# A change to a kernel

A Trainium2 kernel in raw Bass. Each change is traced through the code before it is run; then its result is given, and at the end why.

## The inputs

From the reference program:

~~~python
kernel_name = 'mk_hybrid_d1_jaxref_r8_3c020f'
~~~

The reference program's inputs, by name, type and shape:

~~~text
L0_attn_a_hidden_states: float32 [4, 512, 128]
L0_attn_a_rms1_w: float32 [128]
L0_attn_a_rms2_w: float32 [128]
L0_attn_a_in_proj_w: float32 [128, 512]
L0_attn_a_conv_w: float32 [256, 1, 4]
L0_attn_a_conv_b: float32 [256]
L0_attn_a_x_proj_w: float32 [256, 96]
L0_attn_a_dt_proj_w: float32 [64, 256]
L0_attn_a_dt_proj_b: float32 [256]
L0_attn_a_A_log: float32 [256, 16]
L0_attn_a_D_skip: float32 [256]
L0_attn_a_out_proj_w: float32 [256, 128]
L0_attn_a_router_w: float32 [128, 8]
L0_attn_a_Wg: float32 [8, 128, 512]
L0_attn_a_Wu: float32 [8, 128, 512]
L0_attn_a_Wd: float32 [8, 512, 128]
L0_attn_b_W_dq: float32 [64, 128]
L0_attn_b_W_uq: float32 [128, 64]
L0_attn_b_W_dkv: float32 [64, 128]
L0_attn_b_W_uk: float32 [128, 64]
L0_attn_b_W_uv: float32 [128, 64]
L0_attn_b_W_o: float32 [128, 128]
L0_ffn_w_gate: int32 [384, 128]
L0_ffn_w_up: int32 [384, 128]
L0_ffn_w_down: int32 [128, 384]
~~~

## The kernel

This version passes the check below. Parts that the changes do not touch are left out, as marked.

~~~python
from contextlib import ExitStack
import concourse.bass as bass
# ... lines 3 to 8 stand in the diff
ACT = mybir.ActivationFunctionType
AX = mybir.AxisListType.X
P = 128
EPS = 1e-5
NEG = -1.0e38
class Chain:
    def __init__(self, eng, sem):
        self.eng, self.sem, self.n = eng, sem, 0
    def link(self, ins):
        self.n += 1
        ins.then_inc(self.sem, 1)
        self.eng.wait_ge(self.sem, self.n)
def build(nc, x_in, rms1_w, rms2_w, in_proj_w, conv_w, conv_b, x_proj_w, dt_proj_w, dt_proj_b,
          A_log, D_skip, out_proj_w, router_w, Wg, Wu, Wd, W_dq, W_uq, W_dkv, W_uk, W_uv, W_o,
          w_gate, w_up, w_down, out):
    NB, L, D = x_in.shape
    NT = NB * L // P
    TB = L // P
    DI = in_proj_w.shape[1] // 2
    CT = DI // P
# ... lines 29 to 31 left out
    NE, _, FF = Wg.shape
    FT = FF // P
    HID = w_gate.shape[0]
    HT = HID // P
    QL, KVL = W_dq.shape[0], W_dkv.shape[0]
    NH, HS = 16, D // 16
    HG = 4
    HB = 2
    HL = HB * L
# ... lines 41 to 46 left out
    with ctx:
        def sb(name, shape, dt=F32):
            return ctx.enter_context(nc.sbuf_tensor(name, shape, dt))
        def sem(name):
            return ctx.enter_context(nc.semaphore(name))
        ps = ctx.enter_context(nc.psum_tensor("ps", [P, 8, 512], F32))
        def bank(k, n=1):
            return ps[:, k, :] if n == 1 else ps[:, k:k + n, :]
# ... lines 55 to 57 left out
        xT = sb("xT", [P, 2, L])
        stats = sb("stats", [P, NT, 6])
        mv = sb("mv", [P, NT, 2])
        small = sb("small", [P, 4, NT])
        ident = sb("ident", [P, P])
        cmask = sb("cmask", [P, L])
# ... lines 64 to 66 left out
        moew = sb("moew", [P, 2, 3, FF])
# ... lines 68 to 70 left out
        mT = sb("mT", [P, D])
        vx = sb("vx", [P, D])
        w1c = sb("w1c", [P, 1])
        w2c = sb("w2c", [P, 1])
        rw = sb("rw", [P, NE])
        wtok = sb("wtok", [P, NT, NE])
        iota8 = sb("iota8", [P, NE])
        wqq = sb("wqq", [P, D])
        junk_r = sb("junk_r", [P, 2 * TB])
# ... lines 80 to 88 stand in the diff
                n *= s
            words = n if dt != BF16 else n // 2
            a = arena[:, at[0]:at[0] + words]
            at[0] += words
            assert at[0] <= ARENA, at[0]
            if dt != F32:
                a = a.bitcast(dt)
            names = " ".join(f"a{i}" for i in range(len(shape)))
            if len(shape) == 1:
                return a
            return a.rearrange(f"p ({names}) -> p {names}", **{f"a{i}": s for i, s in enumerate(shape)})
# ... lines 100 to 113 left out
        h2T = carve([NB, L])
# ... lines 115 to 121 left out
        bc3 = carve([HL], BF16)
        scan_from = at[0]
        v = carve([HB, CT, L])
        u = carve([HB, CT, L])
        bcr = carve([HB, L])
        bcm = carve([HB, L], BF16)
# ... lines 128 to 138 stand in the diff
        adq, auq, adkv, auk, auv, ao = (carve([P]) for _ in range(6))
        auqT, aoT, aqqT, akT, av = (carve([P]) for _ in range(5))
        at[0] = moe_from
        sg = carve([2, L])
        hh = carve([2, FT, L])
        moe_to = at[0]
# ... lines 145 to 167 stand in the diff
        s_aw = sem("attn_ffn_weights_loaded")
        s_out = sem("out_stored")
        s_dch = sem("dve_chain")
# ... lines 171 to 177 left out
        s_var = sem("variance_ready")
        s_rstd = sem("rstd_ready")
# ... lines 180 to 193 left out
        s_ones = sem("ones_placed")
        s_vv0 = sem("attn_buffers_cleared")
# ... lines 196 to 214 left out
        s_rx = sem("router_shifted")
        s_re = sem("router_exp")
        s_wt = sem("router_weights_ready")
        s_mw = [sem(f"expert_loaded{k}") for k in range(2)]
# ... lines 219 to 224 stand in the diff
        s_fx = sem("ffn_input_ready")
        s_fn = sem("ffn_normalised")
        s_ft = sem("ffn_transposed")
        s_fxT = sem("ffn_xT_ready")
        s_fg = sem("ffn_gate_done")
        s_fu = sem("ffn_up_done")
# ... lines 231 to 234 left out
        s_an = sem("attn_normalised")
        s_at = sem("attn_transposed")
        s_axT = sem("attn_xT_ready")
        s_aq = sem("attn_qk_done")
        s_av = sem("attn_v_done")
        s_qh = sem("first_part_ready")
# ... lines 241 to 246 stand in the diff
        s_m3 = sem("max_parts_ready")
        s_mt = sem("max_transposed")
        s_mr = sem("max_rows_ready")
        s_mp = [sem(f"max_rows_placed{b}") for b in range(NB)]
        s_s2 = sem("scores_k_major")
# ... lines 252 to 257 left out
        def wait(eng, s, n):
            if not isinstance(n, int) or n > 0:
                eng.wait_ge(s, n)
# ... lines 261 to 271 left out
        for e in range(CT):
            rows = x_proj_w[e * P:e * P + P, :]
# ... lines 274 to 277 left out
        def turn(rows, cols=P):
            turn.n += 1
            return ps[0:rows, (turn.n - 1) % 8, 0:cols]
        turn.n = 0
        prep = []
        for src, dst in ((0, wgT), (1, wuT), (2, None)):
# ... lines 284 to 288 left out
        prep += [(turn(QL), auq[:, 0:QL], ident[:], True, auqT[0:QL, :], 0),
                 (turn(P), ao[:, :], ident[:], True, aoT[:, :], 0),
                 (turn(P), adq[0:QL, :], auqT[0:QL, :], False, wqq[:], n0 + 1),
                 (turn(P), auqT[0:QL, :], adq[0:QL, :], False, aqqT[:, :], n0 + 1),
                 (turn(KVL), auk[:, 0:KVL], aqqT[:, :], False, akT[0:KVL, :], n0 + 4),
                 (turn(KVL), auv[:, 0:KVL], aoT[:, :], False, av[0:KVL, :], n0 + 2),
# ... lines 295 to 324 stand in the diff
                    parts[name](*args)
        @block.sync
        def _(sp):
            sp.sem_inc(s_dbx, 4)
            sp.sem_inc(s_scan, 4)
            sp.sem_inc(s_ys, 4)
            sp.sem_inc(s_hc, 2)
            sp.sem_inc(s_hm, 2)
            sp.sem_inc(s_dn, 8)
            sp.sem_inc(s_acc, 2)
            for b in range(NB):
                sp.dma_start(x[:, tiles(b), :], xd[b]).then_inc(s_x[b], 16)
# ... lines 337 to 342 left out
            ):
                sp.dma_start(dst, src).then_inc(s_aw, 16)
            with sp.Fori(0, NE // 2) as pair:
                e0 = pair * 2
                for k in range(2):
                    sp.wait_ge(s_dn, e0 * 4 + 4 * (k + 1))
                    e = e0 + k
                    for i, w in enumerate((Wg, Wu)):
                        sp.dma_start(moew[:, k, i, :],
# ... lines 352 to 377 stand in the diff
            sp.wait_ge(s_out, 16 * NB)
        @block.gpsimd
        def _(pool):
            G = nc.gpsimd
            ch = Chain(pool, s_pch)
            G.memset(ident[:], 0.0)
            G.memset(selr[:, :], 0.0)
# ... lines 385 to 389 left out
            G.affine_select(out=cmask[:, L - P:L], in_=cmask[:, L - P:L], compare_op=ALU.is_ge, fill=NEG,
                            base=0, pattern=[[-1, P]], channel_multiplier=1)
            G.affine_select(out=kmask[:], in_=kmask[:], compare_op=ALU.is_ge, fill=NEG,
                            base=0, pattern=[[1, P]], channel_multiplier=-1)
            G.iota(iota8[:], pattern=[[1, NE]], base=0, channel_multiplier=0,
                   allow_small_or_imprecise_dtypes=True)
            for q in range(3):
# ... lines 397 to 411 stand in the diff
                                    xc[:, :, c * L:c * L + L], ALU.mult).then_inc(s_dx, 1)
                pool.wait_ge(s_dx, HB * h + HB)
                with pool.Fori(0, NS // 2) as pair:
                    n0 = pair * 2
                    for k in range(2):
                        n = n0 + (h * NS + k)
                        pool.wait_ge(s_bs, n + 1)
                        for e in range(CT):
# ... lines 420 to 437 stand in the diff
                if b:
                    pool.wait_ge(s_qk[b - 1][w], 16 * 14)
                G.tensor_copy(qp[:, w, 1, :], qr[:, w, :]).then_inc(s_qp, 1)
                pool.wait_ge(s_qp, 2 * n + 1)
# ... lines 442 to 448 stand in the diff
                ch.link(G.tensor_copy(first, src))
# ... lines 450 to 460 stand in the diff
            ch = Chain(act, s_ach)
            for dst, src in loads:
                act.dma_start(dst, src).then_inc(s_w, 16)
            S.preload_act_table(ACT.Exp)
            act.wait_ge(s_w, 16 * len(loads))
            S.activation(aneg[:, :, :], aneg[:, :, :], ACT.Exp).then_inc(s_aexp, 1)
            act.wait_ge(s_aw, 16 * 9)
            S.copy(wflt[:, :, :], wint[:, :, :]).then_inc(s_wflt, 1)
            for h in range(HB):
                for c in range(HB):
                    b = HB * h + c
                    act.wait_ge(s_tr, b + 1)
                    S.activation(xT[:, c, :], bank(c), ACT.Copy, scale=w1c[:, 0:1]).then_inc(s_xT, 1)
                for c in range(HB):
                    b = HB * h + c
                    banks = ((2, 3, 4, 5), (6, 7, 0, 1))[c]
                    for e in range(CT):
                        act.wait_ge(s_ip, 4 * b + e + 1)
                        S.copy(xip[:, c, e, 4:4 + L], bank(banks[e])).then_inc(s_xi, 1)
                    for e in range(CT):
                        act.wait_ge(s_ip, 4 * b + 2 + e + 1)
                        S.activation(zs[:, e, c * L:c * L + L], bank(banks[2 + e]), ACT.Silu).then_inc(s_zs, 1)
# ... lines 483 to 488 left out
                for c in range(HB):
                    b = HB * h + c
                    act.wait_ge(s_pj, 2 * b + 1)
                    S.copy(dts[0:RK, c, :], ps[0:RK, (4, 0)[c], :]).then_inc(s_dts, 1)
                S.preload_act_table_set("natural_log_exp_and_others")
                for c in range(HB):
# ... lines 495 to 497 left out
                    S.activation(u[:, c, :, :], u[:, c, :, :], ACT.Ln, bias=1.0).then_inc(s_u, 1)
                act.wait_ge(s_dl, HB * h + HB)
                act.wait_ge(s_dx, HB * h + HB)
                with act.Fori(0, NS // 2) as pair:
                    n0 = pair * 2
                    for k in range(2):
# ... lines 504 to 506 left out
                        S.copy(bs[:, k, :].rearrange("p (c l) -> p c l", c=HB), bank(6, 2)).then_inc(s_bs, 1)
                        for e in range(CT):
                            act.wait_ge(s_scan, 2 * n + e + 1)
                            S.activation(dA[:, k, e, :].rearrange("p (c l) -> p c l", c=HB)[:, :, 1:L],
                                         delta[:, e, :].rearrange("p (c l) -> p c l", c=HB)[:, :, 1:L],
                                         ACT.Exp, scale=aneg[:, e, bass.ds(n0 + k, 1)]).then_inc(s_da, 1)
                for c in range(HB):
                    b = HB * h + c
                    act.wait_ge(s_tr2, b + 1)
                    S.activation(h2T[:, b, :], bank(6 + c), ACT.Copy, scale=w2c[:, 0:1]).then_inc(s_h2T, 1)
                act.wait_ge(s_rx, h + 1)
                S.activation(small_r(h), small_r(h), ACT.Exp).then_inc(s_re, 1)
            act.wait_ge(s_wt, HB)
            S.preload_act_table(ACT.Silu)
            with act.Fori(0, NE // 2) as pair:
                e0 = pair * 2
                for j in range(2 * NB):
                    for f in range(FT):
                        m = e0 * (NB * FT) + (j * FT + f)
                        act.wait_ge(s_g, m + 1)
                        act.wait_ge(s_hm, m + 1)
# ... lines 528 to 536 stand in the diff
                    act.wait_ge(s_qk[b - 1][w], 16 * 14)
                S.copy(qp[:, w, 0, :], bank(7)).then_inc(s_qh, 1)
            def vals(b):
                act.wait_ge(s_av, b + 1)
                S.copy(vv[:, b, :, :, 0:HS], bank(7).rearrange("p (t h d) -> p t h d", t=TB, d=HS)).then_inc(s_vv, 1)
            def place_max(b):
                act.wait_ge(s_mt, b + 1)
# ... lines 544 to 549 stand in the diff
                    wait(act, s_pv, c - 1)
                act.wait_ge(s_s2, 2 * c + q + 1)
                S.activation(pt[:, c % 2, 2 * q:2 * q + 2, kt * P:L], ps[:, 2 * q:2 * q + 2, kt * P:L],
                             ACT.Exp).then_inc(s_ex, 1)
            def outputs(c):
                if c % TB == TB - 1:
                    b, n = c // UNITS, c // TB
                    act.wait_ge(s_pv, c + 1)
                    wait(act, s_ott, b * TB)
# ... lines 559 to 578 stand in the diff
        def _(dve):
            V = nc.vector
            ch = Chain(dve, s_dch)
            count = {"var": 0}
            def moments(src, b, n=TB):
# ... lines 584 to 590 left out
            def power(n):
                count["var"] += 1
                n.then_inc(s_var, 1)
                dve.wait_ge(s_rstd, count["var"])
            def normalise(dst, src, t, rcol):
# ... lines 596 to 609 left out
            for n, (src, _, _, _, dst, _) in enumerate(prep):
# ... lines 611 to 616 left out
                else:
                    V.tensor_copy(dst, src).then_inc(s_wpc, 1)
            for h in range(HB):
                for c in range(HB):
                    b = HB * h + c
                    sl = slice(TB * b, TB * b + TB)
# ... lines 623 to 638 left out
                for c in range(HB):
                    b = HB * h + c
                    cs = slice(c * L, c * L + L)
                    src = ps[0:96, (5, 1)[c], :]
# ... lines 643 to 647 left out
                    V.tensor_tensor(bc3[64:96, cs], bcr[64:96, c, :], bcm[64:96, c, :],
                                    ALU.subtract).then_inc(s_bc3, 1)
# ... lines 650 to 657 left out
                for c in range(HB):
                    b = HB * h + c
                    dve.wait_ge(s_u, b + 1)
                    V.scalar_tensor_tensor(delta[:, :, c * L:c * L + L], v[:, c, :, :], 0.0, u[:, c, :, :],
                                           ALU.max, ALU.add).then_inc(s_dl, 1)
# ... lines 663 to 666 left out
                with dve.Fori(0, NS // 2) as pair:
                    n0 = pair * 2
                    for k in range(2):
                        n = n0 + (h * NS + k)
                        for e in range(CT):
# ... lines 672 to 674 left out
                            V.tensor_tensor_scan(hst[:, e, :], dA[:, k, e, :], dBx[:, k, e, :], 0.0,
                                                 ALU.mult, ALU.add).then_inc(s_scan, 1)
                        dve.wait_ge(s_cps, n + 1)
                        for e in range(CT):
                            dve.wait_ge(s_scan, 2 * n + e + 5)
                            dve.wait_ge(s_ys, 2 * n + e + 1)
                            V.tensor_tensor(hC[:, k, e, :].rearrange("p (c l) -> p c l", c=HB),
                                            hst[:, e, :].rearrange("p (c l) -> p c l", c=HB),
                                            bank(4, 2), ALU.mult).then_inc(s_hc, 1)
# ... lines 684 to 687 left out
                for c in range(HB):
                    b = HB * h + c
                    dve.wait_ge(s_op, b + 1)
                    V.tensor_tensor(r[:, tiles(b), :], bank(4 + c).rearrange("p (j d) -> p j d", j=TB),
                                    r[:, tiles(b), :], ALU.add).then_inc(s_r, 1)
                dve.wait_ge(s_r, HB * h + HB)
                sl = slice(2 * TB * h, 2 * TB * h + 2 * TB)
# ... lines 695 to 709 left out
                V.tensor_tensor(sc, lg, m8.unsqueeze(2).to_broadcast([P, NTH, NE]), ALU.subtract).then_inc(s_rx, 1)
# ... lines 711 to 719 left out
                ch.link(last)
                ch.link(V.tensor_copy(rmax[:, :, 0:2], ridx[:, :, 0:2]))
                io = iota8[:, :].unsqueeze(1).to_broadcast([P, NTH, NE])
                V.tensor_tensor(req[:, 0], io, rmax[:, :, 0:1].to_broadcast([P, NTH, NE]), ALU.is_equal)
                ch.link(V.tensor_tensor(req[:, 1], io, rmax[:, :, 1:2].to_broadcast([P, NTH, NE]), ALU.is_equal))
# ... lines 725 to 732 stand in the diff
                    dve.wait_ge(s_u2, m + 1)
                    if f == 0:
                        dve.wait_ge(s_dn, e0 * NB + j + 7)
                    V.tensor_tensor(hh[:, j % 2, f, :], sg[:, f % 2, :], bank(2 + f % 2), ALU.mult).then_inc(s_hm, 1)
                def add(j):
                    b = j % NB
                    dve.wait_ge(s_dn, e0 * NB + j + 9)
                    for t in range(TB):
                        last = V.scalar_tensor_tensor(r[:, TB * b + t, :], ps[:, 4 + j % 2, t * P:t * P + P],
                                                      wtok[:, TB * b + t, bass.ds(e0 + j // NB, 1)],
                                                      r[:, TB * b + t, :], ALU.mult, ALU.add)
                    last.then_inc(s_acc, 1)
                for j in range(2 * NB):
                    for f in range(FT):
# ... lines 747 to 759 stand in the diff
                last.then_inc(done, 1)
            def norm(b):
                if b < 2:
                    dve.wait_ge(s_ft, b + 3)
# ... lines 764 to 788 stand in the diff
                o = bank(7).rearrange("p (h w) -> p h w", w=32)
                V.reciprocal(rs[:, qt, :], o[:, :, HS]).then_inc(s_rs, 1)
                dve.wait_ge(s_rs, n)
# ... lines 792 to 798 stand in the diff
                        ch.link(V.tensor_tensor(x[:, tiles(b), :], x[:, tiles(b), :], r[:, tiles(b), :], ALU.add))
# ... lines 800 to 806 stand in the diff
                    dve.wait_ge(s_fu, m + 1)
                    if f == 0:
                        wait(dve, s_fd, p * NB + b - 1)
                    V.tensor_tensor(fhh[:, b % 2, f, :], fsg[:, m % 2, :], bank(2 + m % 2), ALU.mult).then_inc(s_fh, 1)
                def add(b):
                    q = p * NB + b
                    dve.wait_ge(s_fd, q + 1)
                    V.scalar_tensor_tensor(x[:, tiles(b), :], bank(4 + b % 2).rearrange("p (j d) -> p j d", j=TB),
                                           DQ * DQ, x[:, tiles(b), :], ALU.mult, ALU.add).then_inc(s_fa, 1)
                head(0)
                for b in range(NB):
                    if b + 1 < NB:
                        head(b + 1)
                    for f in range(HT):
                        hid(b, f)
# ... lines 822 to 828 stand in the diff
            attend(parts)
            ffn(1)
        @block.tensor
        def _(pe):
            T = nc.tensor
            def mm(o, l, rr, start=True, stop=True):
                return T.matmul(o, l, rr, start=start, stop=stop)
# ... lines 836 to 838 left out
            for n, (o, l, rr, turned, _, need) in enumerate(prep):
                wait(pe, s_wpc, max(need, n - 7))
                (T.transpose(o, l, rr) if turned else mm(o, l, rr)).then_inc(s_wp, 1)
            pe.wait_ge(s_wpc, NPREP)
            pe.wait_ge(s_dconst, 1)
            for h in range(HB):
                if h:
                    pe.wait_ge(s_rx, h)
# ... lines 847 to 853 left out
                for c in range(HB):
                    banks = ((2, 3, 4, 5), (6, 7, 0, 1))[c]
                    for m in range(4):
                        mm(bank(banks[m]), ipw[:, m * P:m * P + P], xT[:, c, :]).then_inc(s_ip, 1)
# ... lines 858 to 878 left out
                for c in range(HB):
                    b = HB * h + c
                    pe.wait_ge(s_dts, b + 1)
                    for e in range(CT):
                        mm(bank((2, 6)[c] + e), dtw[0:RK, e * P:e * P + P], dts[0:RK, c, :]).then_inc(s_dtp, 1)
# ... lines 884 to 907 left out
                for bk, r0, done in ((6, 0, s_bps), (4, NS, s_cps)):
                    for c in range(HB):
                        last = mm(bank(bk + c), sel[0:96, r0, :], bc3[0:96, c * L:c * L + L])
                    last.then_inc(done, 1)
# ... lines 912 to 931 left out
                for c in range(HB):
                    b = HB * h + c
                    pe.wait_ge(s_h2, b + 1)
                    for j in range(TB):
                        last = T.transpose(ps[:, 6 + c, j * P:j * P + P], nb[:, c, j, :], ident[:])
                    last.then_inc(s_tr2, 1)
                for c in range(HB):
                    b = HB * h + c
                    pe.wait_ge(s_h2T, b + 1)
                    for j in range(TB):
# ... lines 942 to 956 stand in the diff
                    pe.wait_ge(s_acc, e0 * NB + j + 1)
                    for t in range(TB):
                        for f in range(FT):
                            last = mm(ps[:, 4 + j % 2, t * P:t * P + P], hh[:, j % 2, f, t * P:t * P + P],
                                      moew[:, k, 2, f * P:f * P + P], start=(f == 0), stop=(f == FT - 1))
# ... lines 962 to 968 stand in the diff
                            down(j - 1)
                down(2 * NB - 1)
            pe.wait_ge(s_acc, 2 + NE * NB)
            bank7_read = [[(s_fxT, NB)]]
            def bank7(reader, count):
# ... lines 974 to 976 left out
            def turn(b):
                pe.wait_ge(s_an, b + 1)
                bank7((s_axT,), (b + 1,))
                for j in range(TB):
                    last = T.transpose(ps[:, 7, j * P:j * P + P], nb[:, b % 2, j, :], ident[:])
                last.then_inc(s_at, 1)
# ... lines 983 to 1006 stand in the diff
                for qt in range(TB):
                    last = T.transpose(max_rows[:, qt * P:qt * P + P],
                                       m3[:, b % 2, qt, :, :, :].rearrange("p r c j -> p (r c j)"), identb[:])
                last.then_inc(s_mt, 1)
            def scores(c, q):
                b, u, kt = c // UNITS, c // TB % 4, c % TB
                if c % UNITS == 0 and q == 0:
# ... lines 1014 to 1022 stand in the diff
            def values(c):
                b, u, kt = c // UNITS, c // TB % 4, c % TB
                pe.wait_ge(s_ex, 2 * c + 2)
                if kt == 0:
                    wait(pe, s_ot, c // TB)
                for g in range(4):
                    last = mm(ps[32 * g:32 * g + 32, 6, kt * P:L], vv[:, b, kt, 4 * u + g, :],
                              pt[:, c % 2, g, kt * P:L], start=(kt == 0), stop=(kt == TB - 1))
                last.then_inc(s_pv, 1)
            def finish(b, qt):
                pe.wait_ge(s_ot, 4 * (b + 1))
                bank7((s_ya,), (b * TB + qt + 1,))
                for u in range(4):
# ... lines 1036 to 1042 stand in the diff
                    pe.wait_ge(s_fn, q + 1)
                    wait(pe, s_fxT, q - 1)
                    for j in range(TB):
                        last = T.transpose(ps[:, 6 + b % 2, j * P:j * P + P], nb[:, b % 2, j, :], ident[:])
                    last.then_inc(s_ft, 1)
                def gate_up(b, f):
                    m = (p * NB + b) * HT + f
                    wait(pe, s_fh, m - 1)
                    mm(bank(m % 2), wgT[:, f * P:f * P + P], xT[:, b % 2, :]).then_inc(s_fg, 1)
                    mm(bank(2 + m % 2), wuT[:, f * P:f * P + P], xT[:, b % 2, :]).then_inc(s_fu, 1)
                def down(b):
                    q = p * NB + b
                    pe.wait_ge(s_fh, q * HT + HT)
                    wait(pe, s_fa, q - 1)
# ... lines 1057 to 1062 left out
                for b in range(NB):
                    if b + 1 < NB:
                        head(b + 1)
                    pe.wait_ge(s_fxT, p * NB + b + 1)
                    for f in range(HT):
                        gate_up(b, f)
# ... lines 1069 to 1080 stand in the diff
        "dt_proj_b", "A_log", "D_skip", "out_proj_w", "router_w", "Wg", "Wu", "Wd"]
_INS = ["L0_attn_a_" + n for n in _INS] + ["L0_attn_b_" + n for n in
                                           ("W_dq", "W_uq", "W_dkv", "W_uk", "W_uv", "W_o")]
_INS += ["L0_ffn_" + n for n in ("w_gate", "w_up", "w_down")]
_SHAPE = (4, 512, 128)
def kernel(**inputs):
# ... lines 1087 to 1092 left out
    for name in _INS:
        a = _np.ascontiguousarray(inputs[name])
        arrays[f"in_{name}"] = a
        args.append(nc.dram_tensor(f"in_{name}", a.shape, _mybir.dt.from_np(a.dtype), kind="ExternalInput").ap())
# ... lines 1097 to 1100 left out
~~~

## The check

Each version is built for the chip and then run in the instruction-level simulator with its race detector on. The run must end, and the outputs must be finite and agree with the reference within bounds. A version can fail by a data race, a semaphore race, a deadlock, NaN or inf, wrong values, a read of memory that it has not written, or a refusal by the build. The simulator fills memory that was never written with NaN and refuses most reads of bytes that still belong to an earlier tile. The race detector takes semaphore waits and drains, with what follows from them, as order. Queue order serves between TensorE's matmuls and transposes, except in the row-tile case below; on another engine it does not order a compute instruction's write after an earlier compute instruction's read, whatever the distance. It also counts as data races, when nothing orders them, two engines on one PSUM bank and 32-partition quadrant, reads included; two matmuls from different row tiles of one tiling mode into one bank and quadrant; and two Pool instructions in which different Q7 cores both read or both write the same 16 partitions, the cores being counted from each operand's start partition. A wait on an engine's compute instruction covers its earlier compute instructions. Most reads of SBUF or PSUM bytes last written under another tensor's name are refused, padding included.

## Change 1, to the kernel above

~~~diff
--- before.py
+++ after.py
@@ -3,6 +3,7 @@
 from concourse import mybir
 F32 = mybir.dt.float32
 BF16 = mybir.dt.bfloat16
+F32R = mybir.dt.float32r
 I32 = mybir.dt.int32
 U32 = mybir.dt.uint32
 ALU = mybir.AluOpType
@@ -80,9 +81,23 @@
         rmax = sb("rmax", [P, 2 * TB, 8])
         ridx = sb("ridx", [P, 2 * TB, 8], U32)
         req = sb("req", [P, 2, 2 * TB, NE])
-        ARENA = 38 * 1024
+        ARENA = 32 * 1024
         arena = sb("arena", [P, ARENA])
         at = [0]
+        LATE = 4 * CT * HL
+        with nc.sbuf_tensor("late", [P, LATE], F32) as late:
+            pass
+        w_hi = sb("w_hi", [P, 2, 2, FF], F32R)
+        w_lo = sb("w_lo", [P, 2, 2, FF], F32R)
+        x_hi = sb("x_hi", [P, NB, L], F32R)
+        x_lo = sb("x_lo", [P, NB, L], F32R)
+        def late_carve(first, shape):
+            n = 1
+            for d in shape:
+                n *= d
+            names = " ".join(f"a{i}" for i in range(len(shape)))
+            return late[:, first:first + n].rearrange(f"p ({names}) -> p {names}",
+                                                      **{f"a{i}": d for i, d in enumerate(shape)})
         def carve(shape, dt=F32):
             n = 1
             for s in shape:
@@ -128,11 +143,11 @@
         v_to = at[0]
         at[0] = scan_from
         bs = carve([2, HL])
-        dA = carve([2, CT, HL])
-        dBx = carve([2, CT, HL])
+        dA = late_carve(0, [2, CT, HL])
+        dBx = late_carve(LATE // 2, [2, CT, HL])
         hst = carve([CT, HL])
         hC = carve([2, CT, HL])
-        assert v_to <= at[0]
+        at[0] = max(at[0], v_to)
         at[0] = scan_from
         wint = carve([3, HID], I32)
         wflt = carve([3, HID])
@@ -145,23 +160,28 @@
         at[0] = 0
         QR = 7 * HS
         MR = QR + 3
-        qq = carve([NB, NH // 2, L], BF16)
-        pt = carve([2, 4, L])
-        assert at[0] >= moe_to
-        kk = carve([NB, NH // 2, L], BF16)
-        vv = carve([NB, TB, NH, 32])
-        ot = carve([4, L])
+        SL = 3
+        onesr = carve([L], BF16)
+        zeror = carve([L], BF16)
+        assert at[0] <= 2 * DI
+        qq = carve([SL, NH // 2, L], BF16)
+        pt = late_carve(0, [2, 4, L])
+        ot = late_carve(8 * L, [4, L])
         qp = carve([2, 3, L], BF16)
-        qr = carve([2, L])
+        qr = late_carve(12 * L, [2, L])
         nm = carve([2, TB, 2, NH // 2])
         nr = carve([2, TB, 2, NH // 2])
         m3 = carve([2, TB, 2, 3, NH // 2], BF16)
         mrow = carve([2, L], BF16)
-        onesr = carve([L], BF16)
-        junk = carve([2, L])
+        junk = late_carve(14 * L, [2, L])
+        assert 16 * L <= LATE
         rs = carve([TB, NH])
         yn = carve([TB, D])
         fsg = carve([2, L])
+        xA = carve([L])
+        at[0] = max(at[0], moe_to)
+        kz = carve([SL, 2, NH // 2, L], BF16)
+        vv = carve([NB, TB, NH, 32])
         fhh = moew[:, :, :, :]
         s_x = [sem(f"x_loaded{b}") for b in range(NB)]
         s_w = sem("mamba_weights_loaded")
@@ -219,6 +239,8 @@
         s_g = sem("gate_done")
         s_u2 = sem("up_done")
         s_sg = sem("silu_done")
+        s_ws = sem("expert_split")
+        s_hs = sem("moe_input_split")
         s_hm = sem("hidden_ready")
         s_dn = sem("down_done")
         s_acc = sem("expert_added")
@@ -241,6 +263,7 @@
         s_qr = sem("rest_ready")
         s_qp = sem("parts_ready")
         s_qk = [[sem(f"{w}_rows_placed{b}") for w in "qk"] for b in range(NB)]
+        s_qz = [sem(f"q_zeros_placed{b}") for b in range(NB)]
         s_vv = sem("v_ready")
         s_s1 = sem("scores_q_major")
         s_mx = sem("row_max_ready")
@@ -295,30 +318,49 @@
                  (turn(P), adkv[0:KVL, :], akT[0:KVL, :], False, mT[:], n0 + 5),
                  (turn(P), adkv[0:KVL, :], av[0:KVL, :], False, vx[:], n0 + 6)]
         NPREP = len(prep)
-        PAIRS, UNITS, LAG = NH // 2, (NH // 4) * TB, 3
-        steps, later = [("vals", 0)], []
+        turns = (((0, 0, 0), (0, 2, P)), ((1, 0, 0), (1, 2, P)), ((0, 1, 0), (1, 1, 2 * P)), ((0, 3, 0),), ((1, 3, 0),))
+        TURNS = len(turns)
+        PAIRS, UNITS, LAG = NH // 2, (NH // 4) * TB, 2
+        uses = {"qk": "qk_rest", "o_turn": "o_add"}
+        steps, later, use = [], [], []
         for a in range(NB * PAIRS + PAIRS + LAG):
             b, j = divmod(a, PAIRS)
-            if j == 0 and b + 1 < NB:
-                later += [("norm", b + 1), ("turn", b + 1), ("qk", b + 1, 0), ("qk", b + 1, 1), ("vals", b + 1)]
+            for n in range(1, NB):
+                if a == max(0, PAIRS * n - 12):
+                    later += [("norm", n), ("normalise", n), ("turn", n), ("qk", n, 0), ("qk", n, 1), ("vals", n)]
             for i in range(2):
                 c = 2 * (a - PAIRS - LAG) + i
-                for q in range(2):
-                    if b < NB:
-                        steps.append(("maxima", b, j, (0, 3, 1, 2)[2 * i + q]))
-                    if 0 <= c < NB * UNITS:
+                unit = 0 <= c < NB * UNITS
+                slots = ((0, 1, 2), (3, None, 4))[i]
+                for q in range(3):
+                    if b < NB and slots[q] is not None:
+                        steps.append(("maxima", b, j, slots[q]))
+                    if unit and q < 2:
                         steps.append(("scores", c, q))
-                if 0 < c <= NB * UNITS:
-                    steps.append(("values", c - 1))
-                    if c % UNITS == 0:
-                        later = [("finish", c // UNITS - 1, qt) for qt in range(TB)] + later
+                    if q == 1:
+                        if 0 < c <= NB * UNITS:
+                            steps.append(("values", c - 1))
+                            if c % UNITS == 0:
+                                later = [("o_turn", c // UNITS - 1, qt) for qt in range(TB)] + later
+                        steps += use
+                        use = []
                 if later:
-                    steps.append(later.pop(0))
+                    part = later.pop(0)
+                    if part:
+                        steps.append(part)
+                        if part[0] in uses:
+                            use = [(uses[part[0]],) + part[1:]]
             if b < NB and j == PAIRS - 1:
                 steps.append(("split_max", b))
-                later.insert(0, ("place_max", b))
-        steps += [("values", NB * UNITS - 1)] + later + [("finish", NB - 1, qt) for qt in range(TB)]
-        early = {(2, 2): ("norm", 0), (3, 0): ("turn", 0), (3, 1): ("qk", 0, 0), (3, 2): ("qk", 0, 1)}
+                later = [None, ("place_max", b)] + later
+        steps.append(("values", NB * UNITS - 1))
+        steps += use
+        for qt in range(TB):
+            steps += [("o_turn", NB - 1, qt), ("o_add", NB - 1, qt)]
+        assert not later
+        early = {(1, 2): [("norm", 0), ("normalise", 0)], (2, 0): [("turn", 0)],
+                 (2, 1): [("qk", 0, 0), ("qk_rest", 0, 0)], (2, 2): [("qk", 0, 1), ("qk_rest", 0, 1)],
+                 (3, 0): [("vals", 0)]}
         def attend(parts, events=None):
             for name, *args in steps if events is None else events:
                 if name in parts:
@@ -352,26 +394,30 @@
                                      w[bass.ds(e, 1), :, :].rearrange("e p f -> (e p) f")).then_inc(s_mw[k], 16)
                     sp.dma_start(moew[:, k, 2, :].rearrange("p (t d) -> p t d", t=FT),
                                  Wd[bass.ds(e, 1), :, :].rearrange("e (t p) d -> p (e t) d", p=P)).then_inc(s_mw[k], 16)
-            sp.wait_ge(s_vv0, 2)
-            for b in range(NB):
+            sp.wait_ge(s_vv0, 3)
+            for g in range(SL):
                 for r in range(2):
-                    sp.dma_start(kk[64 * r + QR:64 * r + MR, b, :, :],
+                    sp.dma_start(kz[64 * r + QR:64 * r + MR, g, r, :, :],
                                  onesr[0:3, :].unsqueeze(1).to_broadcast([3, PAIRS, L])).then_inc(s_ones, 16)
+            sp.wait_ge(s_acc, 2 + NE * NB)
             def place_qk(b, w):
-                dst, parts = ((qq, (0, 0, 1, 0, 2, 1, 1)), (kk, (0, 1, 0, 2, 0, 1, 2)))[w]
+                g = b % SL
+                if b >= SL:
+                    sp.wait_ge(s_s2, 2 * UNITS * (b - SL + 1))
+                if w == 0:
+                    for r in range(2):
+                        sp.dma_start(qq[64 * r + QR:64 * r + 64, g, :, :],
+                                     zeror[0:64 - QR, :].unsqueeze(1).to_broadcast([64 - QR, PAIRS, L])
+                                     ).then_inc(s_qz[b], 16)
                 sp.wait_ge(s_qp, 2 * (2 * b + w) + 2)
-                for n, part in enumerate(parts):
+                for n, part in enumerate(((0, 0, 1, 0, 2, 1, 1), (0, 1, 0, 2, 0, 1, 2))[w]):
                     for r in range(2):
-                        sp.dma_start(dst[64 * r + HS * n:64 * r + HS * n + HS, b, :, :],
+                        rows = slice(64 * r + HS * n, 64 * r + HS * n + HS)
+                        sp.dma_start(kz[rows, g, r, :, :] if w else qq[rows, g, :, :],
                                      qp[64 * r:64 * r + 64, w, part, :]).then_inc(s_qk[b][w], 16)
-            def place_max(b):
-                sp.wait_ge(s_mr, b + 1)
-                for r in range(2):
-                    sp.dma_start(qq[64 * r + QR:64 * r + MR, b, :, :],
-                                 mrow[3 * PAIRS * r:3 * PAIRS * (r + 1), b % 2, :]).then_inc(s_mp[b], 16)
             place_qk(0, 0)
             place_qk(0, 1)
-            attend(dict(qk=place_qk, place_max=place_max))
+            attend(dict(qk_rest=place_qk))
             for b in range(NB):
                 sp.wait_ge(s_fa, NB + b + 1)
                 sp.dma_start(od[b], x[:, tiles(b), :]).then_inc(s_out, 16)
@@ -397,15 +443,17 @@
                 ch.link(G.affine_select(out=selr[:, :], in_=selr[:, :], compare_op=ALU.not_equal, fill=1.0,
                                         base=-2 * NS * q, pattern=[[-1, 2 * NS]], channel_multiplier=1))
             pool.sem_inc(s_const, 1)
-            def powers(n, col, width, src=1):
-                pool.wait_ge(s_var, n)
-                G.tensor_tensor(small[:, 2, col:col + width], small[:, src, col:col + width],
+            asked = [0]
+            def powers(col, width):
+                asked[0] += 1
+                pool.wait_ge(s_var, asked[0])
+                G.tensor_tensor(small[:, 2, col:col + width], small[:, 1, col:col + width],
                                 neghalf[:, col:col + width], ALU.pow).then_inc(s_rstd, 1)
             for h in range(HB):
                 for c in range(HB):
                     b = HB * h + c
-                    powers(5 * h + 2 * c + 1, TB * b, TB)
-                    powers(5 * h + 2 * c + 2, TB * b, TB)
+                    powers(TB * b, TB)
+                    powers(TB * b, TB)
                 for c in range(HB):
                     pool.wait_ge(s_dl, HB * h + c + 1)
                     G.tensor_tensor(dx[:, :, c * L:c * L + L], delta[:, :, c * L:c * L + L],
@@ -420,18 +468,18 @@
                             pool.wait_ge(s_scan, 2 * n + e + 1)
                             G.tensor_tensor(dBx[:, k, e, :], dx[:, e, :], bs[:, k, :],
                                             ALU.mult).then_inc(s_dbx, 1)
-                powers(5 * h + 5, 2 * TB * h, 2 * TB)
+                powers(2 * TB * h, 2 * TB)
             pool.wait_ge(s_op, NB)
             ch.link(G.memset(vv[:, :, :, :, :].rearrange("p b t h w -> p (b t h) w"), 0.0))
             G.memset(vv[:, :, :, :, :].rearrange("p b t h w -> p (b t h) w")[:, :, HS:HS + 1],
                      1.0).then_inc(s_vv0, 1)
-            G.memset(onesr[:, :], 1.0).then_inc(s_vv0, 1)
-            def ffn_powers(p):
-                for b in range(NB):
-                    powers(5 * HB + NB * p + b + 1, TB * b, TB)
-            ffn_powers(0)
+            G.memset(onesr[:, :], 1.0)
+            G.memset(zeror[:, :], 0.0).then_inc(s_vv0, 1)
+            G.memset(kz[:, :, :, :, :].rearrange("p g r j l -> p (g r j l)").bitcast(F32), 0.0).then_inc(s_vv0, 1)
             def norm(b):
-                powers(5 * HB + NB + b + 1, TB * b, TB)
+                powers(TB * b, TB)
+            for b in (0, 1, 2, 0, 3):
+                norm(b)
             def split_qk(b, w):
                 n = 2 * b + w
                 pool.wait_ge(s_qr, n + 1)
@@ -442,7 +490,7 @@
                 G.tensor_tensor(qp[:, w, 2, :], qr[:, w, :], qp[:, w, 1, :], ALU.subtract).then_inc(s_qp, 1)
             def split_max(b):
                 k = b % 2
-                pool.wait_ge(s_mx, (b + 1) * NH * TB)
+                pool.wait_ge(s_mx, (b + 1) * PAIRS * TURNS)
                 wait(pool, s_mt, b - 1)
                 src, rest = nm[:, k, :, :, :], nr[:, k, :, :, :]
                 first, second, third = (m3[:, k, :, :, c, :] for c in range(3))
@@ -450,11 +498,11 @@
                 ch.link(G.tensor_tensor(rest, src, first, ALU.subtract))
                 ch.link(G.tensor_copy(second, rest))
                 G.tensor_tensor(third, rest, second, ALU.subtract).then_inc(s_m3, 1)
-            norm(0)
             split_qk(0, 0)
             split_qk(0, 1)
-            attend(dict(norm=norm, qk=split_qk, split_max=split_max))
-            ffn_powers(2)
+            attend(dict(norm=norm, qk_rest=split_qk, split_max=split_max))
+            for b in range(NB):
+                norm(b)
         @block.scalar
         def _(act):
             S = nc.scalar
@@ -528,9 +576,8 @@
                         S.activation(sg[:, f % 2, :], bank(f % 2), ACT.Silu).then_inc(s_sg, 1)
             def turn(b):
                 act.wait_ge(s_at, b + 1)
-                if b < 2:
-                    act.wait_ge(s_fu, HT * (b + 3))
-                S.copy(xT[:, b % 2, :], bank(7)).then_inc(s_axT, 1)
+                wait(act, s_av, b)
+                S.copy(xA[:, 0:L], bank(7)).then_inc(s_axT, 1)
             def first_part(b, w):
                 act.wait_ge(s_aq, 2 * b + w + 1)
                 if b:
@@ -544,6 +591,10 @@
                 if b >= 2:
                     act.wait_ge(s_mp[b - 2], 32)
                 S.copy(mrow[0:3 * NH, b % 2, :], max_rows).then_inc(s_mr, 1)
+                act.wait_ge(s_mr, b + 1)
+                for r in range(2):
+                    act.dma_start(qq[64 * r + QR:64 * r + MR, b % SL, :, :],
+                                  mrow[3 * PAIRS * r:3 * PAIRS * (r + 1), b % 2, :]).then_inc(s_mp[b], 16)
             def exps(c, q):
                 kt = c % TB
                 if q == 0:
@@ -559,20 +610,24 @@
                     S.copy(ot[:, n % 4, :], bank(6)).then_inc(s_ot, 1)
             parts = dict(turn=turn, qk=first_part, vals=vals, place_max=place_max, scores=exps, values=outputs)
             def ffn(p):
+                def copy(b):
+                    act.wait_ge(s_ft, p * NB + b + 1)
+                    S.copy(xT[:, b % 2, :], bank(6 + b % 2)).then_inc(s_fxT, 1)
+                copy(0)
                 for b in range(NB):
                     q = p * NB + b
-                    act.wait_ge(s_ft, q + 1)
-                    S.copy(xT[:, b % 2, :], bank(6 + b % 2)).then_inc(s_fxT, 1)
                     for f in range(HT):
                         m = q * HT + f
                         act.wait_ge(s_fg, m + 1)
                         wait(act, s_fh, m - 1)
                         S.activation(fsg[:, m % 2, :], bank(m % 2), ACT.Silu, scale=DQ).then_inc(s_fs, 1)
+                        if f == 0 and b + 1 < NB:
+                            copy(b + 1)
                         if p == 0 and (b, f) in early:
-                            attend(parts, [early[b, f]])
+                            attend(parts, early[b, f])
             ffn(0)
             S.preload_act_table(ACT.Exp)
-            act.wait_ge(s_vv0, 2)
+            act.wait_ge(s_vv0, 3)
             attend(parts)
             ffn(1)
         @block.vector
@@ -725,8 +780,16 @@
                 ch.link(V.tensor_tensor(req[:, 0], req[:, 0], req[:, 1], ALU.add))
                 V.tensor_tensor(sc, sc, req[:, 0], ALU.mult).then_inc(s_wt, 1)
             dve.wait_ge(s_wt, HB)
-            with dve.Fori(0, NE // 2) as pair:
-                e0 = pair * 2
+            def split_input(b):
+                ch.link(V.tensor_copy(x_hi[:, b, :], h2T[:, b, :]))
+                V.tensor_tensor(x_lo[:, b, :], h2T[:, b, :], x_hi[:, b, :].bitcast(F32),
+                                ALU.subtract).then_inc(s_hs, 1)
+            def split_expert(n, k):
+                dve.wait_ge(s_mw[k], n)
+                w, hi, lo = (a[:, k, 0:2, :].rearrange("p w f -> p (w f)") for a in (moew, w_hi, w_lo))
+                ch.link(V.tensor_copy(hi, w))
+                V.tensor_tensor(lo, w, hi.bitcast(F32), ALU.subtract).then_inc(s_ws, 1)
+            def experts(e0, more):
                 def hidden(j, f):
                     m = e0 * (NB * FT) + (j * FT + f)
                     dve.wait_ge(s_sg, m + 1)
@@ -747,13 +810,28 @@
                         hidden(j, f)
                         if f == 1 and j:
                             add(j - 1)
+                    if j % NB == 1:
+                        if j < NB:
+                            split_expert(e0 * 24 + 48, 1)
+                        elif more:
+                            split_expert(e0 * 24 + 96, 0)
                 add(2 * NB - 1)
+            split_input(0)
+            split_expert(48, 0)
+            for b in range(1, NB):
+                split_input(b)
+            with dve.Fori(0, NE // 2 - 1) as pair:
+                experts(pair * 2, True)
+            experts(NE - 2, False)
             dve.wait_ge(s_acc, 2 + NE * NB)
             ln_n = [0]
-            def layernorm(b, k, done):
+            def layernorm_start(b):
                 sl = slice(TB * b, TB * b + TB)
                 moments(x, b)
-                power(V.tensor_scalar(small[:, 1, sl], mv[:, sl, 1], EPS, None, ALU.add))
+                count["var"] += 1
+                V.tensor_scalar(small[:, 1, sl], mv[:, sl, 1], EPS, None, ALU.add).then_inc(s_var, 1)
+            def layernorm_end(b, k, done):
+                dve.wait_ge(s_rstd, count["var"])
                 for j in range(TB):
                     t = TB * b + j
                     last = normalise(nb[:, k, j, :], x[:, t, :], t, small[:, 2, t:t + 1])
@@ -764,25 +842,26 @@
                     dve.wait_ge(s_fa, b + 1)
                 else:
                     dve.wait_ge(s_at, b - 1)
-                layernorm(b, b % 2, s_an)
+                layernorm_start(b)
+            def normalise_block(b):
+                layernorm_end(b, b % 2, s_an)
             def rest_part(b, w):
                 dve.wait_ge(s_qh, 2 * b + w + 1)
                 wait(dve, s_qp, 2 * (2 * b + w - 2) + 2)
                 V.tensor_tensor(qr[:, w, :], bank(7), qp[:, w, 0, :], ALU.subtract).then_inc(s_qr, 1)
-            nmax = [0]
-            def maxima(b, j, qt):
-                w = (qt + 1) * P
-                for r in range(2):
-                    m = nmax[0]
-                    nmax[0] += 1
-                    dve.wait_ge(s_s1, m + 1)
-                    if b >= 2 and m % (2 * PAIRS * TB) == 0:
-                        dve.wait_ge(s_m3, b - 1)
-                    wait(dve, s_mx, m - 1)
-                    V.tensor_tensor_reduce(out=junk[:, m % 2, 0:w], in0=ps[:, 4 + m % 2, 0:w],
-                                           in1=cmask[:, L - w:L], scale=-1.0, scalar=3.0e38,
-                                           op0=ALU.add, op1=ALU.min,
-                                           accum_out=nm[:, b % 2, qt, r, j:j + 1]).then_inc(s_mx, 1)
+            def maxima(b, j, n):
+                m = (b * PAIRS + j) * TURNS + n
+                dve.wait_ge(s_s1, m + 1)
+                if b >= 2 and j == n == 0:
+                    dve.wait_ge(s_m3, b - 1)
+                wait(dve, s_mx, m - 1)
+                for r, qt, col in turns[n]:
+                    w = (qt + 1) * P
+                    last = V.tensor_tensor_reduce(out=junk[:, m % 2, col:col + w], in0=ps[:, 4 + m % 2, col:col + w],
+                                                  in1=cmask[:, L - w:L], scale=-1.0, scalar=3.0e38,
+                                                  op0=ALU.add, op1=ALU.min,
+                                                  accum_out=nm[:, b % 2, qt, r, j:j + 1])
+                last.then_inc(s_mx, 1)
             def finish(b, qt):
                 n = b * TB + qt + 1
                 dve.wait_ge(s_ott, n)
@@ -792,7 +871,7 @@
                 ch.link(V.tensor_tensor(yn[:, qt, :].rearrange("p (h d) -> p h d", d=HS), o[:, :, 0:HS],
                                         rs[:, qt, :].unsqueeze(2).to_broadcast([P, NH, HS]), ALU.mult))
                 V.tensor_tensor(x[:, TB * b + qt, :], x[:, TB * b + qt, :], yn[:, qt, :], ALU.add).then_inc(s_ya, 1)
-            parts = dict(norm=norm, qk=rest_part, maxima=maxima, finish=finish)
+            parts = dict(norm=norm, normalise=normalise_block, qk_rest=rest_part, maxima=maxima, o_add=finish)
             def ffn(p):
                 def head(b):
                     if p == 0:
@@ -800,7 +879,8 @@
                     else:
                         dve.wait_ge(s_ya, TB * (b + 1))
                     wait(dve, s_ft, p * NB + b - 1)
-                    layernorm(b, b % 2, s_fn)
+                    layernorm_start(b)
+                    layernorm_end(b, b % 2, s_fn)
                 def hid(b, f):
                     m = (p * NB + b) * HT + f
                     dve.wait_ge(s_fs, m + 1)
@@ -822,7 +902,7 @@
                         if f == 1 and b:
                             add(b - 1)
                         if p == 0 and (b, f) in early:
-                            attend(parts, [early[b, f]])
+                            attend(parts, early[b, f])
                 add(NB - 1)
             ffn(0)
             dve.wait_ge(s_fa, NB)
@@ -942,15 +1022,19 @@
                         t = c * TB + j
                         last = mm(ps[:, 4, t * NE:t * NE + NE], h2T[:, b, j * P:j * P + P], rw[:])
                 last.then_inc(s_rt, 1)
-            pe.wait_ge(s_rx, HB)
+            pe.wait_ge(s_hs, NB)
             with pe.Fori(0, NE // 2) as pair:
                 e0 = pair * 2
                 def gate_up(j, f):
                     k, b = j // NB, j % NB
                     m = e0 * (NB * FT) + (j * FT + f)
+                    fs = slice(f * P, f * P + P)
                     pe.wait_ge(s_hm, m + 1)
-                    mm(bank(f % 2), moew[:, k, 0, f * P:f * P + P], h2T[:, b, :]).then_inc(s_g, 1)
-                    mm(bank(2 + f % 2), moew[:, k, 1, f * P:f * P + P], h2T[:, b, :]).then_inc(s_u2, 1)
+                    for i, done in enumerate((s_g, s_u2)):
+                        o = bank(2 * i + f % 2)
+                        mm(o, w_hi[:, k, i, fs], x_hi[:, b, :], True, False)
+                        mm(o, w_hi[:, k, i, fs], x_lo[:, b, :], False, False)
+                        mm(o, w_lo[:, k, i, fs], x_hi[:, b, :], False, True).then_inc(done, 1)
                 def down(j):
                     k = j // NB
                     pe.wait_ge(s_hm, e0 * (NB * FT) + (j * FT + FT + 2))
@@ -962,7 +1046,7 @@
                     last.then_inc(s_dn, 1)
                 for j in range(2 * NB):
                     if j % NB == 0:
-                        pe.wait_ge(s_mw[j // NB], e0 * 24 + 48)
+                        pe.wait_ge(s_ws, e0 + (j // NB + 1))
                     for f in range(FT):
                         gate_up(j, f)
                         if f == 0 and j:
@@ -983,24 +1067,24 @@
             def qk(b, w):
                 bank7((s_qh, s_qr), (2 * b + w + 1,) * 2)
                 pe.wait_ge(s_axT, b + 1)
-                mm(bank(7), (wqq, mT)[w][:], xT[:, b % 2, :]).then_inc(s_aq, 1)
+                mm(bank(7), (wqq, mT)[w][:], xA[:, 0:L]).then_inc(s_aq, 1)
             def vals(b):
                 bank7((s_vv,), (b + 1,))
                 for j in range(TB):
-                    last = mm(ps[:, 7, j * P:j * P + P], xT[:, b % 2, j * P:j * P + P], vx[:])
+                    last = mm(ps[:, 7, j * P:j * P + P], xA[:, j * P:j * P + P], vx[:])
                 last.then_inc(s_av, 1)
-            nmax = [0]
-            def maxima(b, j, qt):
-                if nmax[0] % (2 * PAIRS * TB) == 0:
+            def maxima(b, j, n):
+                if j == n == 0:
                     for w in range(2):
                         pe.wait_ge(s_qk[b][w], 16 * 14)
-                for r in range(2):
-                    m = nmax[0]
-                    nmax[0] += 1
-                    rows = slice(64 * r, 64 * r + QR)
-                    wait(pe, s_mx, m - 1)
-                    mm(ps[:, 4 + m % 2, 0:(qt + 1) * P], qq[rows, b, j, qt * P:qt * P + P],
-                       kk[rows, b, j, 0:(qt + 1) * P]).then_inc(s_s1, 1)
+                    pe.wait_ge(s_qz[b], 32)
+                m = (b * PAIRS + j) * TURNS + n
+                wait(pe, s_mx, m - 1)
+                for r, qt, col in turns[n]:
+                    w = (qt + 1) * P
+                    last = mm(ps[:, 4 + m % 2, col:col + w], qq[:, b % SL, j, qt * P:qt * P + P],
+                              kz[:, b % SL, r, j, 0:w])
+                last.then_inc(s_s1, 1)
             def place_max(b):
                 pe.wait_ge(s_m3, b + 1)
                 bank7((s_mr,), (b + 1,))
@@ -1014,9 +1098,8 @@
                     pe.wait_ge(s_mp[b], 32)
                 wait(pe, s_ex, 2 * (c - 1) + q + 1)
                 for r in range(2):
-                    rows = slice(64 * r, 64 * r + MR)
-                    mm(ps[:, 2 * q + r, kt * P:L], kk[rows, b, 2 * u + q, kt * P:kt * P + P],
-                       qq[rows, b, 2 * u + q, kt * P:L], stop=False)
+                    mm(ps[:, 2 * q + r, kt * P:L], kz[:, b % SL, r, 2 * u + q, kt * P:kt * P + P],
+                       qq[:, b % SL, 2 * u + q, kt * P:L], stop=False)
                 for r in range(2):
                     last = mm(ps[:, 2 * q + r, kt * P:kt * P + P], identb[:], kmask[:], start=False)
                 last.then_inc(s_s2, 1)
@@ -1036,7 +1119,7 @@
                     last = T.transpose(ps[:, 7, u * P:u * P + P], ot[:, u, qt * P:qt * P + P], ident[:])
                 last.then_inc(s_ott, 1)
             parts = dict(turn=turn, qk=qk, vals=vals, maxima=maxima, place_max=place_max, scores=scores,
-                         values=values, finish=finish)
+                         values=values, o_turn=finish)
             def ffn(p):
                 def head(b):
                     q = p * NB + b
@@ -1069,12 +1152,12 @@
                         if f == 0 and b:
                             down(b - 1)
                         if p == 0 and (b, f) in early:
-                            attend(parts, [early[b, f]])
+                            attend(parts, early[b, f])
                 down(NB - 1)
             ffn(0)
             pe.wait_ge(s_fa, NB)
-            pe.wait_ge(s_vv0, 2)
-            pe.wait_ge(s_ones, 16 * 2 * NB)
+            pe.wait_ge(s_vv0, 3)
+            pe.wait_ge(s_ones, 16 * 2 * SL)
             attend(parts)
             ffn(1)
 _INS = ["hidden_states", "rms1_w", "rms2_w", "in_proj_w", "conv_w", "conv_b", "x_proj_w", "dt_proj_w",
~~~

### Trace

1. Hunks in order.
 - `F32R` is added.
 - ARENA drops from 38K to 32K words. `late` (LATE words) is opened and closed, then `w_hi`, `w_lo`, `x_hi`, `x_lo` are allocated.
 - dA and dBx move to `late`, so hst and hC shift within the arena.
 - The attention carve gets SL=3 slots, `kz`, `zeror`, `xA`; pt, ot, qr, junk go to `late`.
 - Semaphores s_ws, s_hs, s_qz are added.
 - The step list, `turns` and `early` are rewritten.
 - SP: ones go into kz, zeros into qq, slots are reused, and max placing moves to Act.
 - Pool: a counter in `powers`, memsets of kz and zeror, a new norm order.
 - Act: `turn` into xA, the DMA of mrow, `copy(b+1)` after f == 0.
 - DVE: `split_input`, `split_expert`, `experts` in a Fori plus one unrolled call, layernorm in two halves, grouped maxima.
 - PE: three F32R matmuls per gate or up, waits on s_ws and s_hs, full-height maxima and scores.

2. Space. NB=4, L=512, D=128; the definitions give CT=2, HL=1024, PAIRS=8. LATE = 4*2*1024 = 8192 words. In the arena: onesr and zeror take 256 each, 512 in all, so `assert at[0] <= 2 * DI` needs DI=256, which holds. qq ends at 6656, qp at 8192, nm to mrow at 9152, fsg at 10752, xA at 11264. The old assertion bounded moe_to by 8192+4096 = 12288, so kz starts at 12288 or less; with 12288 for kz and 8192 for vv the end is at most 32768 = ARENA. The whole SBUF total cannot be formed from the printed lines.

3. Can the bytes of `late` collide with w_hi and the others? With FF=256 (consistent with the f%2 banks), the four take 1024+1024+2048+2048 = 6144 words. dA and dBx are last read by the scan; DVE waits `s_scan, 2 * n + e + 5`, so those reads are over before `split_input`. pt and ot (words 0 to 6144) are written by Act after ffn(0), which follows s_acc, hence after PE's last read of w_lo and x_lo. qr and junk sit above 6144. Each is written as `late` before being read. This closes.

4. hst now covers u, and hC covers bcr and bcm. Scan waits on dA data, which Act makes only after `act.wait_ge(s_dl, HB * h + HB)`, so u is read by then. At h=1 Act rewrites u after `act.wait_ge(s_rx, h + 1)`, which follows s_op. Lines 672 to 674 are left out, but dA has to be awaited there.

5. Pool's order `(0, 1, 2, 0, 3)` against DVE: head(0), head(1), head(2), then early (1, 2) norm(0), then head(3). They agree. `vals(0)` is now early, before Act's `act.wait_ge(s_vv0, 3)`. Is its vv write ordered after Pool's memset? The chain is Pool memset, later pow with s_rstd, DVE normalise with s_an, PE turn with s_at, Act; a wait on an engine's compute instruction covers its earlier compute instructions. Closed.

6. Early turn(0) at (2, 0) needs `s_fxT` at 4. PE issues head(3) at the start of b=2; Act does `copy(b + 1)` at f == 0 of b=2, ahead of the early part. No cycle. xT slot 1 is rewritten after s_fg of block 2, behind PE's block 1 reads.

7. Slots of qq and kz. b=3 returns to slot 0 after `sp.wait_ge(s_s2, 2 * UNITS * (b - SL + 1))` = 32, all of block 0's scores. Those run at a=10 to 17, and maxima(3) at a=24, so no deadlock. Rows 59 to 63 of qq are zeroed by DMA and awaited by `s_qz[b], 32`; kz's other half is zero from the memset, so full contraction gives no NaN. The mrow DMA follows s_mr, s_m3 and s_mx, so the maxima reads of these rows are over.

8. Expert weights. `split_expert(48, 0)` makes s_ws 1; j=1 makes it 2; j=5 makes it 3 for the next pair. PE waits e0+1 at j=0 and e0+2 at j=4: 1, 2, then 3, 4. s_mw values: e0=0 gives 48 for slot 1 and 96 for slot 0's next; e0=2 gives 96 and 144. SP's reload of slot 0 needs four downs of this pair; down(3) is issued at j=4, so DVE at j=5 can wait. w_hi slot 0 is rewritten at j=5, after `s_u2` of j=5 covers PE's reads at j=0 to 3. All of this closes.

9. Within `split_expert` the order of the pair of DVE operations rests on `ch.link(V.tensor_copy(hi, w))`, before `V.tensor_tensor(lo, w, hi.bitcast(F32), ALU.subtract)`. `link` runs `self.n += 1` in Python and emits `wait_ge(self.sem, self.n)` with a fixed integer. Is that integer right on each trip of `with dve.Fori(0, NE // 2 - 1) as pair:`? The body is traced once, so call its two waits N+1 (slot 1) and N+2 (slot 0).
 - Trip 0: s_dch goes N to N+1, the wait N+1 is real; then N+2, real.
 - Trip 1: before the copy s_dch is already N+2. The copy will raise it to N+3, but the wait asks N+1 and passes at once. The slot 0 wait asks N+2 and also passes at once.
 - The last trip is the same, only further behind.
 The other counts in this body, such as `e0 * NB + j + 9`, are made from the loop variable; this one is not.

10. Does the loop make more than one trip? iota8 is [P, NE], and the router keeps eight maxima per row (`rmax` of width 8), which points to NE=8 and 3 trips. Does another wait stand between the copy and the subtract? None: the subtract follows directly, and s_ws is raised only by it. The Trainium skill's VectorE page says that the drain does not make a same-engine read-after-write safe and that without a semaphore the tail of the previous write is read stale. So on trip 1 the subtract reads hi without order after the copy's write.

11. Afterwards `experts(NE - 2, False)` and later links also ask values below the real count by 2 per extra trip (4 with three trips). So the waits in moments and finish no longer hold either. All increments of s_dch come from DVE in one order, and the wait passes by an older increment, so the report fits the memory access rather than the semaphore.

12. Legality of F32R: tensor_copy and subtract write F32R tiles, both matmul operands are F32R, and each output is one bank with start and stop set once. The Trainium skill does not say anything against it.

13. Forecast: the fault of steps 9 and 10 holds on every schedule with two or more trips, and is met in MoE, before attention. It should show as a data race on w_hi between the DVE copy and the DVE subtract. Remaining doubt is the unprinted SBUF total.

Verdict before the run: it fails with a data race (chance of passing: 4 in 100).

### Result

The version failed with a data race.

~~~text
RaceCondition: Single-core race (core 0)
READ(w_hi) without proper synchronization with prior op WRITE(w_hi) which is DVE instruction #485, but this READ is only synchronized with DVE instructions through #478.
Prior Instruction I-2063 : DVE TensorCopy wait:S[expert_loaded1]>=R[DVE_tmp_2060] out=[dt.float32r@w_hi_set+1024:[[2048, 128], [1, 1024]]] in=[dt.float32@moew_set+1536:[[3072, 128], [1, 1024]]]  update:S[dve_chain]++1
Current Instruction I-2065 : DVE TensorTensor wait:S[dve_chain]>=70 out=[dt.float32r@w_lo_set+1024:[[2048, 128], [1, 1024]]] in=[dt.float32@moew_set+1536:[[3072, 128], [1, 1024]], dt.float32@w_hi_set+1024:[[2048, 128], [1, 1024]]] op=AluOpType.subtract  update:S[expert_split]++1
~~~

## Trying a fix

Step 9 of the trace already found this fault: the subtract I-2065 waits on `dve_chain` for the fixed count 70, which an earlier trip's increments satisfy, so its read of `w_hi` is ordered only through #478, short of the copy, #485. This repair takes its counts from `e0`; letting both instructions raise `s_ws` supplies them and leaves the chain straight-line.

~~~diff
--- before.py
+++ after.py
@@ -785,8 +785,9 @@
                 V.tensor_tensor(x_lo[:, b, :], h2T[:, b, :], x_hi[:, b, :].bitcast(F32),
                                 ALU.subtract).then_inc(s_hs, 1)
-            def split_expert(n, k):
+            def split_expert(n, k, done):
                 dve.wait_ge(s_mw[k], n)
                 w, hi, lo = (a[:, k, 0:2, :].rearrange("p w f -> p (w f)") for a in (moew, w_hi, w_lo))
-                ch.link(V.tensor_copy(hi, w))
+                V.tensor_copy(hi, w).then_inc(s_ws, 1)
+                dve.wait_ge(s_ws, done)
                 V.tensor_tensor(lo, w, hi.bitcast(F32), ALU.subtract).then_inc(s_ws, 1)
             def experts(e0, more):
@@ -813,10 +814,10 @@
                     if j % NB == 1:
                         if j < NB:
-                            split_expert(e0 * 24 + 48, 1)
+                            split_expert(e0 * 24 + 48, 1, e0 * 2 + 3)
                         elif more:
-                            split_expert(e0 * 24 + 96, 0)
+                            split_expert(e0 * 24 + 96, 0, e0 * 2 + 5)
                 add(2 * NB - 1)
             split_input(0)
-            split_expert(48, 0)
+            split_expert(48, 0, 1)
             for b in range(1, NB):
                 split_input(b)
@@ -1047,5 +1048,5 @@
                 for j in range(2 * NB):
                     if j % NB == 0:
-                        pe.wait_ge(s_ws, e0 + (j // NB + 1))
+                        pe.wait_ge(s_ws, e0 * 2 + 2 * (j // NB + 1))
                     for f in range(FT):
                         gate_up(j, f)
~~~

Each split now adds two to `s_ws`. The copies reach 1, 3, 5, then 7, 9, matching the DVE waits; PE waits for 2, 4, 6, 8, after the subtracts. Later increments follow PE's waits through `s_u2`, so no semaphore race arises. `s_dch` is no longer raised in this loop, which also restores the later links. No space or semaphore is added. The remaining risk is a second fault in the rewritten attention, which this race may have hidden. Chance of passing: 69 in 100.

The patched version passed the check.

The pass confirms that counts built from `e0` order each subtract after its copy, and the check finds no second fault in the rewritten attention; the patched version was not run on a chip. The patch cures the fault: PE still waits for both subtracts, and no overlap or part of the change is given up. No other printed `ch.link` inside a hardware loop needs mending. The short later waits of step 11 were not tested apart from the race.

## Why change 1 failed

A wait orders a read only if its threshold cannot be met before the write ends, so on a semaphore that grows on each trip the threshold must grow too.

The rule comes from the code; on the Trainium skill's VectorE page a same-engine read after a write without a semaphore was measured stale. Before the change PE read `moew` directly behind `s_mw` counts made from `e0`, and no printed line of this loop used the chain.

That page measured a `[P,1]` statistic and the tail of a tile; whether this whole-tile read would come back stale on a chip is not shown.

The trace in hindsight. Steps 9 and 10 decided it and reached the real cause. Step 3 is false in "With FF=256" and "1024+1024+2048+2048 = 6144": the `moew` row of 3072 in the message is 2*3*FF, so FF=512, and the four tensors take 4*2048 = 8192 words, equal to LATE. So qr and junk, from word 6144, may overlap them too; their first writes follow DVE's `dve.wait_ge(s_acc, 2 + NE * NB)`, so the closing survives.

The first result already settles the doubt about total space, since the build went through. Step 4 rested in part on left-out lines, as did step 11 for `moments`. The short waits of step 11 are gone from the patched version, since the loop no longer raises `s_dch`.

To carry over. When a helper that waits on a Python-counted semaphore value is called inside a hardware loop, compare its fixed threshold with the semaphore's value on the second trip; if that value already meets it, build the threshold from the loop variable or supply the order in another way.
